# A change to a kernel

A Trainium2 kernel in raw Bass. Each change is traced through the code before it is run; then its result is given, and at the end why.

## The inputs

From the reference program:

~~~python
kernel_name = 'mk_perceiver_d1_seqx_r4_9e3074'
~~~

The reference program's inputs, by name, type and shape:

~~~text
x: float32 [4, 256, 256]
ctx_512: float32 [4, 4096, 128]
L0_xattn_Wq: float32 [256, 256]
L0_xattn_Wkv: float32 [512, 128]
L0_xattn_Wo: float32 [256, 256]
L0_attn_in_proj_w: float32 [1024, 256]
L0_attn_conv_w: float32 [512, 1, 4]
L0_attn_conv_b: float32 [512]
L0_attn_x_proj_w: float32 [48, 512]
L0_attn_dt_proj_w: float32 [512, 16]
L0_attn_dt_proj_b: float32 [512]
L0_attn_A_log: float32 [512, 16]
L0_attn_D: float32 [512]
L0_attn_out_proj_w: float32 [256, 512]
L0_ffn_w_gate: float32 [1024, 256]
L0_ffn_w_up: float32 [1024, 256]
L0_ffn_w_down: float32 [256, 1024]
~~~

## The kernel

This version passes the check below. Parts that the changes do not touch are left out, as marked.

~~~python
from contextlib import ExitStack
import concourse.bass as bass
from concourse import mybir
F32 = mybir.dt.float32
BF16 = mybir.dt.bfloat16
ALU = mybir.AluOpType
ACT = mybir.ActivationFunctionType
AX_X = mybir.AxisListType.X
P = 128
B = 4
NQ = 256
NK = 4096
D = 256
DL = 128
NH = 16
DH = D // NH
QT = NQ // P
DT = D // P
KT = NK // P
NC = NK // 512
HG = P // DH
HT = NH // HG
STEPS = KT // 4
UNITS = QT * NC
LEAD = 6
PARTS_K = (0, 0, 0, 1, 1, 2)
PARTS_Q = (0, 1, 2, 0, 1, 0)
SROWS = len(PARTS_K) * DH
MROWS = SROWS + 2
VW = DH + 1
K_ON_POOL = (0, 1, 2, 3, 12, 13, 14, 15)
K_ON_VECTOR = tuple(h for h in range(NH) if h not in K_ON_POOL)
RING = 4
EPS = 1e-5
SPACING = 3.65
E = 2 * D
ET = E // P
NS = 16
NX = 3 * NS
FI = 1024
FT = FI // P
ROUND = 1.5 * 2.0 ** 23
NLN = 3
VSTEPS = 124
NWEIGHTS = 11
LOADS = 2 * len(PARTS_K) * 16
def _timetable():
    banks, jobs = {}, {}
    def bank(h, s, *use):
        banks.setdefault((h, s), []).append(use)
    def job(h, s, *what):
        jobs.setdefault((h, s), []).append(what)
    for h in range(NH):
        bank(h, 0, "K", h)
        job(h, 1, "K_sub", h)
        job(h, 3 if h in K_ON_POOL else 1, "K_mid", h)
        bank(h, 1, "proj", h, 0)
        bank(h, 3, "proj", h, 1)
        bank(h, 5, "V", h)
    job(0, 4, "take_residual")
    job(0, 5, "norm_stats", "mix")
    job(0, 6, "norm_ln", "mix")
    job(0, 7, "norm_rows", "mix")
    bank(1, 0, "xnT", "mix")
    for i, at in enumerate([(1, 2), (1, 4), (1, 7), (2, 2)]):
        bank(*at, "in", i)
    at = iter([(1, 3), (1, 5), (1, 4), (1, 6), (1, 7), (2, 0), (2, 1), (2, 2)])
    for tap in range(4):
        for half in range(2):
            job(*next(at), "tap", tap, half)
    job(2, 4, "silu")
    bank(2, 7, "xproj")
    bank(3, 2, "dt", 0)
    bank(3, 2, "dt", 1)
    job(3, 3, "softplus_nabs")
    job(3, 4, "softplus_exp")
    job(3, 5, "softplus_u")
    job(3, 6, "softplus_ln")
    job(3, 7, "softplus_sum")
    job(4, 3, "start_y")
    for n in range(NS):
        T = 35 + int(SPACING * n)
        job(T // 8, T % 8, "decay", n, 0)
        job((T + 1) // 8, (T + 1) % 8, "decay", n, 1)
        job((T + 1) // 8, (T + 1) % 8, "state", n, 0)
        job((T + 2) // 8, (T + 2) % 8, "state", n, 1)
    job(9, 6, "norm_stats", "att")
    job(9, 7, "norm_ln", "att")
    job(10, 1, "norm_rows", "att")
    bank(10, 4, "xnT", "att")
    bank(11, 4, "q", 0)
    bank(11, 7, "q", 1)
    job(12, 7, "q_parts", 0)
    job(13, 0, "q_parts", 1)
    job(11, 6, "gate_y")
    bank(12, 2, "mixout", 0)
    bank(12, 4, "mixout", 1)
    job(12, 5, "norm_stats", "ffn")
    job(12, 6, "norm_ln", "ffn")
    job(12, 7, "norm_rows", "ffn")
    job(13, 0, "x_scale")
    job(13, 1, "quantise_x", 0)
    job(13, 2, "quantise_x", 1)
    bank(13, 4, "xqT")
    for t, at in enumerate((((13, 6), (13, 7), (14, 0), (14, 2), (14, 0), (14, 3), (14, 3), (14, 4), (14, 5), (14, 7), (15, 1)),
                            ((14, 2), (14, 6), (14, 4), (15, 0), (14, 7), (15, 1), (15, 1), (15, 2), (15, 3), (15, 5), (15, 7)))):
        bank(*at[0], "gate", t, 0)
        bank(*at[1], "up", t, 0)
        bank(*at[2], "gate", t, 1)
        bank(*at[3], "up", t, 1)
        job(*at[4], "h_max", t, 0)
        job(*at[5], "h_max", t, 1)
        job(*at[6], "h_scale", t)
        job(*at[7], "quantise_h", t, 0)
        job(*at[8], "quantise_h", t, 1)
        bank(*at[9], "hT", t)
        bank(*at[10], "down", t)
    for h in range(NH):
        bank(h, 6 if h < NH - 1 else 7, "max", h)
    return banks, jobs
BANKS, JOBS = _timetable()
MIXER = ("in", "xproj", "dt", "mixout", "xqT", "gate", "up", "hT", "down")
MIXER_JOBS = ("take_residual", "tap", "silu", "softplus_nabs", "softplus_exp", "softplus_u", "softplus_ln",
              "softplus_sum", "start_y", "decay", "state", "gate_y", "x_scale", "quantise_x", "h_max",
              "h_scale", "quantise_h")
SETUP, AFTER = "setup", "after"
def beside(h, s):
    return BANKS.get((h, s), []) + JOBS.get((h, s), [])
def _order(table, keep=lambda what: True):
    return [what for h in range(NH) for s in range(STEPS) for what in table.get((h, s), ()) if keep(what)]
K_FIRST = [(0, c) for c in range(NC)] + [(1, c) for c in range(3)]
def k_unit(h):
    return (1, h + 3, 0) if h < 5 else (0, h - 5, 1) if h < 13 else (1, h - 13, 1)
def v_unit(h):
    return (1, h, 0) if h < NC else (0, h - NC, 1)
USES_FIRST = [("xnT", "att"), ("q", 0), ("q", 1)]
for _i in range(len(K_FIRST)):
    USES_FIRST += [("K", _i)] + ([("V", _i)] if _i < NC else []) + ([("sums",)] if _i == 3 else [])
USES_FIRST += [("max", NH - 1)]
USES = _order(BANKS)
USES_LAST = [("proj", 0, 0), ("proj", 0, 1), ("xnT", "mix")] + _order(BANKS, lambda u: u[0] in MIXER)
LAST = [("proj", 0, 0), ("proj", 0, 1)]
# ... lines 143 to 145 left out
NF, NU = len(USES_FIRST), len(USES)
assert NF % 2 == 0 and NU % 2 == 0
IN_FIRST = {u: i + 1 for i, u in enumerate(USES_FIRST)}
IN_ROUND = {u: i + 1 for i, u in enumerate(USES)}
IN_LAST = {u: i + 1 for i, u in enumerate(USES_LAST)}
def is_(b, part):
    return isinstance(b, str) and b == part
def bank_uses(b):
    return IN_ROUND if not isinstance(b, str) else IN_FIRST if b == SETUP else IN_LAST
def nth_use(b, use):
    if isinstance(b, str):
        i = IN_FIRST[use] if b == SETUP else IN_LAST[use]
        return (i - 1) % 2, (0 if b == SETUP else (NF + B * NU) // 2) + (i + 1) // 2
    i = IN_ROUND[use]
    return (i - 1) % 2, b * (NU // 2) + (NF // 2 + (i + 1) // 2)
def nth(b, per, n, first=0):
    if isinstance(b, str):
        return n if b == SETUP else B * per + first + n
    return b * per + (first + n)
def build(nc, x, ctxT, wqT, wkT, wvT, woR, winT, conv_w, conv_b, xprojT, dtwT, dtb, A_log, Dw, woutT,
          wgT, wuT, wdT, ident, out):
    es = ExitStack()
    with es:
        def sb(name, shape, dt=F32):
            return es.enter_context(nc.sbuf_tensor(name, shape, dt))
        def sem(name):
            return es.enter_context(nc.semaphore(name))
        def flat(t):
            return t[:, :, :].rearrange("p a b -> p (a b)")
# ... lines 175 to 184 left out
        id_f = sb("id_f", [P, P])
        id_b = sb("id_b", [P, P], BF16)
        wg_q = sb("wg_q", [P, DT, FI], BF16)
        wu_q = sb("wu_q", [P, DT, FI], BF16)
        wd_q = sb("wd_q", [P, FT, D], BF16)
        wsum = sb("wsum", [P, 3])
        wmean = sb("wmean", [P, 3])
        winv = sb("winv", [P, 3])
        gscale = sb("gscale", [P, 1])
        x_next = sb("x_next", [P, QT, D])
        xa = sb("xa", [P, QT, D])
        xm = sb("xm", [P, QT, D])
        x2 = xm
        xn = sb("xn", [P, QT, D])
        xnT = sb("xnT", [P, DT, NQ])
        stats = sb("stats", [P, QT, 6])
        mv = sb("mv", [P, QT, 2])
        ve = sb("ve", [P, QT])
        lnv = sb("lnv", [P, QT])
        rstd = sb("rstd", [P, QT])
        nt = sb("nt", [P, QT])
        qpart = sb("qpart", [P, 3, HT, NQ], BF16)
        kpart = sb("kpart", [P, 3, HT, NK], BF16)
        krest = sb("krest", [P, 512])
        ctx_c = sb("ctx_c", [DL, 2, 512])
        v_all = sb("v_all", [P, NH, KT, VW])
        kp = sb("kp", [P, RING, NK], BF16)
        qp = sb("qp", [P, RING, NQ], BF16)
        wo_s = sb("wo_s", [P, 2, D + 1])
        prob = sb("prob", [P, 2, 4 * NQ])
        oT = sb("oT", [P, 2, NQ])
        ones_f = oT[:, 0, 0:P]
        mx = sb("mx", [P, 2, QT, NC])
        negm = sb("negm", [P, QT])
        mrow = sb("mrow", [P, QT, MROWS], BF16)
        rsum = sb("rsum", [P, QT])
        xbuf = sb("xbuf", [P, ET * (NQ + 3)])
        xpad = xbuf[:, :].rearrange("p (a b) -> p a b", a=ET)
        dBu = xbuf[:, 0:ET * NQ].rearrange("p (a b) -> p a b", a=ET)
        qrest = xbuf[:, 0:HT * NQ].rearrange("p (a b) -> p a b", a=HT)
        zs = sb("zs", [P, ET, NQ])
        xc = sb("xc", [P, ET, NQ])
        y_s = xc
        delta = sb("delta", [P, ET, NQ])
        u_s = sb("u_s", [P, ET, NQ])
        wbuf = sb("wbuf", [P, 4 * E])
        win_s = wbuf[:, :].rearrange("p (a b) -> p a b", a=DT)
        dA = wbuf[:, 0:ET * NQ].rearrange("p (a b) -> p a b", a=ET)
        hs = wbuf[:, ET * NQ:].rearrange("p (a b) -> p a b", a=ET)
# ... lines 234 to 236 left out
        inputs = (dBu, prob[:, 0, :].rearrange("p (a b) -> p a b", a=ET))
# ... lines 238 to 258 left out
        ps_s = es.enter_context(nc.psum_tensor("ps_s", [P, 2, 512], F32))
        ps_m = es.enter_context(nc.psum_tensor("ps_m", [P, 3, 512], F32))
        ps_o = es.enter_context(nc.psum_tensor("ps_o", [P, 512], F32))
        misc = [es.enter_context(nc.psum_tensor(f"misc{k}", [P, 512], F32)) for k in range(2)]
        misc_b = [m[:, :].bitcast(BF16) for m in misc]
        bcd = nc.dram_tensor("bc_scratch", [2 * NS, NQ], F32, kind="Internal").ap()
        s_w = sem("weights_loaded")
        s_raw = sem("ffn_weights_loaded")
        s_cst = sem("ones_set")
        s_tot = sem("weight_sums_ready")
        s_tern = sem("ternary_weights_ready")
        s_alog = sem("exp_a_log_ready")
        s_x = sem("x_loaded")
        s_taken = sem("residual_taken")
        s_win = sem("in_proj_loaded")
        s_dtw = sem("dt_proj_loaded")
        s_ctx = {"K": sem("ctx_for_k_loaded"), "V": sem("ctx_for_v_loaded")}
        s_slot = [sem(f"head_slot{i}_loaded") for i in range(RING)]
        s_wo = [sem("wo_even_loaded"), sem("wo_odd_loaded")]
        s_xfull = [sem("misc_bank0_filled"), sem("misc_bank1_filled")]
        s_xfree = [sem("misc_bank0_read"), sem("misc_bank1_read")]
        s_v = sem("vector_step")
        s_var = {k: sem(f"variance_{k}") for k in ("att", "mix", "ffn")}
        s_ln = {k: sem(f"log_variance_{k}") for k in ("att", "mix", "ffn")}
        s_rstd = {k: sem(f"rstd_{k}") for k in ("att", "mix", "ffn")}
        s_xn = {k: sem(f"normalised_{k}") for k in ("att", "mix", "ffn")}
        s_kr = sem("k_less_hi_on_pool_ready")
        s_khi = sem("k_hi_ready_for_vector")
        s_kmid = sem("k_mid_ready")
        s_klo = sem("k_lo_ready")
        s_q = sem("q_parts_ready")
        s_m = sem("pass1_scores_ready")
        s_red = sem("pass1_scores_reduced")
        s_mrow = sem("maximum_ready")
        s_s = sem("pass2_scores_ready")
        s_exp = sem("exp_done")
        s_pv = sem("pv_done")
        s_oT = sem("head_sums_copied")
        s_tap = sem("convolution_taps")
        s_conv = sem("taps_added")
        s_silu = sem("silu_ready")
        s_nabs = sem("minus_abs_ready")
        s_se = sem("softplus_exp_ready")
        s_su = sem("softplus_u_ready")
        s_sl = sem("softplus_log_ready")
        s_sr = sem("softplus_terms_ready")
        s_du = sem("delta_times_x_ready")
        s_y0 = sem("y_started")
        s_bcw = sem("bc_stored")
        s_B = [sem("b_even_loaded"), sem("b_odd_loaded")]
        s_C = [sem("c_even_loaded"), sem("c_odd_loaded")]
        s_dA = sem("decay_ready")
        s_dBu = sem("input_ready")
        s_scan = sem("states_ready")
        s_hc = sem("states_times_c_ready")
# ... lines 314 to 320 left out
        def fill_wait(eng, b, use):
            k, n = nth_use(b, use)
            if not isinstance(n, int) or n > 1:
                eng.wait_ge(s_xfree[k], n - 1)
        def full_wait(eng, b, use):
            k, n = nth_use(b, use)
            eng.wait_ge(s_xfull[k], n)
        def free_wait(eng, b, use):
            k, n = nth_use(b, use)
            eng.wait_ge(s_xfree[k], n)
        def slot_loads(b, h):
            return nth(b, NH // RING * LOADS, (h // RING + 1) * LOADS)
        block = es.enter_context(nc.Block())
        @block.sync
        def _(sp):
            def load_head(h, which=range(len(PARTS_K))):
                slot, t, r = h % RING, (h % NH) // HG, (h % HG) * DH
                for i in which:
                    rows = slice(i * DH, (i + 1) * DH)
                    sp.dma_start(kp[rows, slot, :], kpart[r:r + DH, PARTS_K[i], t, :]).then_inc(s_slot[slot], 16)
                    sp.dma_start(qp[rows, slot, :], qpart[r:r + DH, PARTS_Q[i], t, :]).then_inc(s_slot[slot], 16)
            def load_ctx(batch, kind, c):
                src = ctxT[0:1] if isinstance(batch, int) else ctxT[bass.ds(batch, 1)]
                sp.dma_start(ctx_c[:, "KV".index(kind), :],
                             src[:, :, c * 512:(c + 1) * 512].rearrange("a p n -> (a p) n")).then_inc(s_ctx[kind], 16)
            def load_wo(h):
                sp.dma_start(wo_s[:, (h + 1) % 2, :], woR[h % NH]).then_inc(s_wo[(h + 1) % 2], 16)
            def load_bc(n, which="BC"):
                for k, s_k in enumerate((s_B, s_C)):
                    if "BC"[k] in which:
                        row = bcd[k * NS + n:k * NS + n + 1, :]
                        sp.dma_start(bc[:, n % 2, k, :], row.broadcast_to([P, NQ])).then_inc(s_k[n % 2], 16)
            def rows_of(t):
                return t.rearrange("a (t p) d -> p (a t) d", p=P)
            def mixer_side(b, what, dst):
# ... lines 356 to 358 left out
                if what == ("dt", 0):
                    free_wait(sp, b, ("xproj",))
                    sp.dma_start(bcd, dbc[NS:NX, :]).then_inc(s_bcw, 16)
                if what == ("dt", 1):
                    sp.wait_ge(s_bcw, nth(b, 16, 16))
                    load_bc(0)
                    load_bc(1)
                if what[0] == "decay" and 1 <= what[1] < NS - 1 and what[2]:
                    sp.wait_ge(s_dBu, nth(b, NS, what[1]))
                    load_bc(what[1] + 1, "B")
                if what[0] == "state" and 1 <= what[1] < NS - 1 and what[2]:
                    n = what[1] + 1
                    sp.wait_ge(s_hc, nth(b, NS, n - 1))
                    load_bc(n, "C")
                if what == ("down", QT - 1):
                    free_wait(sp, b, ("down", QT - 1))
                    sp.dma_start(rows_of(dst), x2[:, :, :]).then_inc(s_out, 16)
            sp.sem_inc(s_out, 16)
# ... lines 377 to 389 left out
                    load_ctx(0, "KV"[i % 2], K_FIRST[i + 2][1])
            load_ctx(0, "V", v_unit(0)[1])
            load_ctx(0, "K", k_unit(0)[1])
            sp.wait_ge(s_klo, NC)
            sp.wait_ge(s_q, QT)
            sp.wait_ge(s_tern, 1)
            for h in range(RING - 1):
                load_head(h)
            with sp.Fori(0, B) as b:
                following = sp.snap((b + 1) % B)
                before = sp.snap((b + (B - 1)) % B)
                for h in range(NH):
                    free_wait(sp, b, ("proj", max(h - 1, 0), 1))
                    load_wo(h)
                    for s in range(STEPS):
                        if s == 0:
                            sp.wait_ge(s_s, nth(b, 2 * NH * STEPS, 2 * h * STEPS + 1))
                            sp.sem_inc(s_gap, 1)
                            if h + RING - 1 == HG:
                                sp.wait_ge(s_klo, nth(b, NH, 5, len(K_FIRST)))
                                sp.sem_inc(s_gap, 1)
                            if h + RING - 1 == NH:
                                sp.wait_ge(s_klo, nth(b, NH, 13, len(K_FIRST)))
                                sp.sem_inc(s_gap, 1)
                                sp.wait_ge(s_q, nth(b, QT, QT, QT))
                                sp.sem_inc(s_gap, 1)
                        if 1 <= s <= len(PARTS_K):
                            load_head(h + RING - 1, [s - 1])
                        for what in beside(h, s):
                            if what[0] in ("K", "V"):
                                unit = k_unit if what[0] == "K" else v_unit
                                _, c, later = unit((h + 1) % NH)
                                full_wait(sp, b, what)
                                load_ctx(following if later or h + 1 == NH else b, what[0], c)
                            if what == ("norm_stats", "mix"):
                                sp.wait_ge(s_taken, nth(b, 1, 1))
                                sp.dma_start(x_next[:, :, :], rows_of(x[bass.ds(following, 1)])).then_inc(s_x, 16)
                            mixer_side(b, what, out[bass.ds(before, 1)])
            for what in LAST:
                mixer_side(AFTER, what, out[B - 1:B])
            sp.wait_ge(s_out, (B + 2) * 16)
        @block.tensor
        def _(pe):
            mm = nc.tensor.matmul
            def transpose_rows(src, ident_t, dst):
                for d in range(DT):
                    for t in range(QT):
                        last = nc.tensor.transpose(dst[:, d * NQ + t * P:d * NQ + (t + 1) * P],
                                                   src[:, t, d * P:(d + 1) * P], ident_t[:, :])
                return last
            def pass1(b, U):
                h, u = U // UNITS, U % UNITS
                slot = h % RING
                if u == 0:
                    pe.wait_ge(s_slot[slot], slot_loads(b, h))
                if not is_(b, SETUP) and U < UNITS + LEAD + 3:
                    pe.wait_ge(s_red, nth(b, NH * UNITS, UNITS + LEAD))
                elif not is_(b, SETUP) or U >= 3:
                    pe.wait_ge(s_red, nth(b, NH * UNITS, U - 2))
                t, c = u // NC, u % NC
                mm(ps_m[:, U % 3, :], qp[0:SROWS, slot, t * P:(t + 1) * P], kp[0:SROWS, slot, c * 512:(c + 1) * 512],
                   start=True, stop=True).then_inc(s_m, 1)
            def pass2(b, h, s, half):
                slot, i = h % RING, 2 * (h * STEPS + s) + half
                if s == 0 and half == 0:
                    if h:
                        free_wait(pe, b, ("max", h - 1))
                    else:
                        pe.wait_ge(s_xfree[1], b * (NU // 2) + NF // 2)
                if i != 1:
                    pe.wait_ge(s_exp, nth(b, 2 * NH * STEPS, max(i - 1, 0), 1))
                for j in range(2):
                    k = 4 * s + 2 * half + j
# ... lines 463 to 465 left out
            def pv(b, T):
                h, s = (T - 1) // STEPS % NH, (T - 1) % STEPS
                pe.wait_ge(s_exp, nth(b, 2 * NH * STEPS, 2 * T, 1))
                if s == 0:
                    pe.wait_ge(s_oT, nth(b, NH, h + 1))
                for j in range(4):
                    last = mm(ps_o[32 * j:32 * j + VW, 0:NQ], v_all[:, h, 4 * s + j, :],
                              prob[:, s % 2, j * NQ:(j + 1) * NQ], start=(s == 0), stop=(s == STEPS - 1))
                last.then_inc(s_pv, 1)
            def fill(b, use):
# ... lines 476 to 490 left out
                if kind == "V":
                    t = 0 if is_(b, SETUP) else v_unit(use[1])[0]
                    buf = use[1] % 2 if is_(b, SETUP) else 1
                    if not is_(b, SETUP):
                        pe.wait_ge(s_ctx["V"], nth(b, 16 * NH, 16 * (use[1] + 1), 16 * (len(K_FIRST) // 2)))
                    fill_wait(pe, b, use)
                    for j in range(4):
                        last = mm(ps_x[:, j * P:(j + 1) * P], ctx_c[:, buf, j * P:(j + 1) * P],
                                  wv_s[:, t * P:(t + 1) * P], start=True, stop=True)
                if kind == "max":
                    pe.wait_ge(s_mrow, 1 if is_(b, SETUP) else nth(b, NH, use[1] + 2))
                    fill_wait(pe, b, use)
# ... lines 503 to 515 left out
                if kind == "q":
                    free_wait(pe, b, ("xnT", "att"))
                    fill_wait(pe, b, use)
                    for d in range(DT):
                        last = mm(ps_x[:, 0:NQ], wq_s[:, d, use[1] * P:(use[1] + 1) * P], xnT[:, d, :],
                                  start=(d == 0), stop=(d == DT - 1))
                if kind == "in":
                    if use[1] == 0:
                        pe.wait_ge(s_win, nth(b, 16, 16))
                        free_wait(pe, b, ("xnT", "mix"))
                    fill_wait(pe, b, use)
                    for j in range(2):
# ... lines 528 to 536 left out
                if kind == "dt":
                    if use[1] == 0:
                        pe.wait_ge(s_dtw, nth(b, 16, 16))
                        free_wait(pe, b, ("xproj",))
                    fill_wait(pe, b, use)
                    for j in range(2):
# ... lines 543 to 556 left out
                if kind in ("gate", "up"):
                    w, t, c = (wg_q if kind == "gate" else wu_q), use[1], use[2]
                    if kind == "gate" and t == 0 and c == 0:
                        free_wait(pe, b, ("xqT",))
                    fill_wait(pe, b, use)
                    for d in range(DT):
# ... lines 563 to 569 left out
                if kind == "down":
                    free_wait(pe, b, ("hT", use[1]))
                    fill_wait(pe, b, use)
                    for i in range(FT):
                        last = mm(ps_x[:, 0:D], f_hT[:, i, :], wd_q[:, i, :], start=(i == 0), stop=(i == FT - 1))
                last.then_inc(s_xfull[k], 1)
            def sum_states(n):
                pe.wait_ge(s_hc, nth(AFTER, NS, n + 1))
                for half in range(2):
                    last = mm(ps_s[:, half, :], id_f[:, :], flat(states[n % 2])[:, half * E:(half + 1) * E],
                              start=(n == 0), stop=(n == NS - 1))
                last.then_inc(s_y, 1)
# ... lines 582 to 595 left out
            with pe.Fori(0, B) as b:
                for h in range(NH):
                    for s in range(STEPS):
                        T = h * STEPS + s
# ... lines 600 to 613 left out
        def _(act):
            f = nc.scalar.activation
            def exp_step(b, s, T):
                for half in range(2):
                    i = 2 * T + half
                    act.wait_ge(s_s, nth(b, 2 * NH * STEPS, i + 1))
                    f(prob[:, s % 2, half * 512:(half + 1) * 512], ps_s[:, i % 2, :], ACT.Exp).then_inc(s_exp, 1)
            def copy_sums(b, h):
                act.wait_ge(s_pv, nth(b, NH * STEPS, h * STEPS + 1))
                f(oT[:, h % 2, :], ps_o[:, 0:NQ], ACT.Copy).then_inc(s_oT, 1)
            def work(b, what):
# ... lines 625 to 628 left out
                if kind == "K":
# ... lines 630 to 635 left out
                    if not is_(b, SETUP) and what[1] in (5, 13):
                        act.wait_ge(s_slot[3], slot_loads(b, what[1] + 2))
                    if is_(b, SETUP) or what[1] in K_ON_POOL:
                        f(rest_of[what[1] % 2 if is_(b, SETUP) else 0][:, :], ps_x[:, :], ACT.Copy)
# ... lines 640 to 642 left out
                if kind == "V":
                    t, c = (0, what[1]) if is_(b, SETUP) else v_unit(what[1])[:2]
                    full_wait(act, b, what)
                    f(v_all[:, t * HG:(t + 1) * HG, 4 * c:4 * c + 4, 0:DH].rearrange("p h j d -> p j h d"),
                      ps_x[:, :].rearrange("p (j h d) -> p j h d", j=4, h=HG), ACT.Copy).then_inc(x_free, 1)
                if kind == "max":
                    full_wait(act, b, what)
                    f(qp[SROWS:MROWS, (what[1] + 1) % RING, :], px_b[SROWS:MROWS, 0:NQ], ACT.Copy).then_inc(x_free, 1)
                if kind == "norm_ln":
                    k = what[1]
# ... lines 653 to 659 left out
                if kind == "q":
                    if what[1] == 0 and not is_(b, SETUP):
                        act.wait_ge(s_scan, nth(b, 2 * NS, 2 * NS))
                    full_wait(act, b, what)
                    f(qrest[:, what[1], :], ps_x[:, 0:NQ], ACT.Copy, scale=DH ** -0.5).then_inc(x_free, 1)
                if kind == "in":
                    i = what[1]
# ... lines 667 to 669 left out
                if kind == "tap":
                    tap, half = what[1:]
                    if tap == 0:
                        free_wait(act, b, ("in", half))
                    if tap == 3 and half == 0:
                        act.wait_ge(s_conv, nth(b, 3, 1))
                    dst = (xc, delta, u_s, delta)[tap]
# ... lines 677 to 680 left out
                if kind == "silu":
                    act.wait_ge(s_conv, nth(b, 3, 3))
                    f(xc[:, :, :], xc[:, :, :], ACT.Silu).then_inc(s_silu, 1)
                    free_wait(act, b, ("in", 3))
                    f(zs[:, :, :], zs[:, :, :], ACT.Silu).then_inc(s_silu, 1)
                    nc.scalar.preload_act_table_set("natural_log_exp_and_others")
# ... lines 687 to 701 left out
                if kind == "decay":
# ... lines 703 to 705 left out
                    if n >= bufs:
                        act.wait_ge(s_scan, nth(b, 2 * NS, 2 * (n - bufs) + half + 1))
                    elif n == 0 and half == 0:
                        act.wait_ge(s_y0, nth(b, 1, 1))
                    for e in (2 * half, 2 * half + 1):
# ... lines 711 to 715 left out
                if kind == "gate":
                    cols = slice(what[2] * 512, (what[2] + 1) * 512)
                    full_wait(act, b, what)
                    f(f_relu[:, cols], ps_x[:, :], ACT.Relu).then_inc(x_free, 1)
                    free_wait(act, b, what)
                    f(f_sq[:, cols], f_relu[:, cols], ACT.Square).then_inc(s_sq, 1)
                if kind == "hT":
# ... lines 723 to 729 left out
                work(SETUP, use)
            with act.Fori(0, B) as b:
                for h in range(NH):
                    for s in range(STEPS):
                        exp_step(b, s, h * STEPS + s)
                        if s == 0:
                            copy_sums(b, h)
                        for what in beside(h, s):
                            work(b, what)
            copy_sums(AFTER, 0)
            for what in LAST:
                work(AFTER, what)
        @block.gpsimd
        def _(pool):
            g = nc.gpsimd
            def input_of(b, n):
                pool.wait_ge(s_B[n % 2], nth(b, NS // 2 * 16, (n // 2 + 1) * 16))
                bufs = 2 if is_(b, AFTER) else 1
                if n >= bufs:
                    pool.wait_ge(s_scan, nth(b, 2 * NS, 2 * (n - bufs) + 2))
                g.tensor_tensor(inputs[n % bufs][:, :, :], u_s[:, :, :], bc[:, n % 2, 0:1, :].broadcast_to([P, ET, NQ]),
                                ALU.mult).then_inc(s_dBu, 1)
            def work(b, what):
                kind = what[0]
                if kind == "K_sub" and not is_(b, SETUP) and what[1] in K_ON_POOL:
                    t, c = k_unit(what[1])[:2]
                    free_wait(pool, b, ("K", what[1]))
                    g.tensor_tensor(krest[:, :], krest[:, :], kpart[:, 0, t, c * 512:(c + 1) * 512],
                                    ALU.subtract).then_inc(s_kr, 1)
                if kind == "K_mid":
                    t, c = K_FIRST[what[1]] if is_(b, SETUP) else k_unit(what[1])[:2]
                    cols = slice(c * 512, (c + 1) * 512)
                    pool.wait_ge(s_kmid, nth(b, NH, what[1] + 1, len(K_FIRST)))
                    rest = rest_of[what[1] % 2 if is_(b, SETUP) else 0]
                    g.tensor_tensor(kpart[:, 2, t, cols], rest[:, :], kpart[:, 1, t, cols], ALU.subtract).then_inc(s_klo, 1)
                if is_(b, AFTER) and kind in ("tap", "softplus_sum", "gate_y"):
                    return
                if kind == "tap" and what[1] and what[2]:
                    tap = what[1]
                    pool.wait_ge(s_tap, nth(b, 8, 2 * tap + 2))
                    if tap > 1:
                        pool.wait_ge(s_conv, nth(b, 3, tap - 1))
                    src = (None, delta, u_s, delta)[tap]
                    g.tensor_tensor(flat(xc), flat(xc), flat(src), ALU.add).then_inc(s_conv, 1)
                if kind == "softplus_sum":
                    pool.wait_ge(s_sr, nth(b, 1, 1))
                    g.tensor_tensor(flat(delta), flat(delta), flat(hs), ALU.subtract).then_inc(s_du, 1)
                    pool.wait_ge(s_du, nth(b, 2, 1))
                    g.tensor_tensor(flat(u_s), flat(delta), flat(xc), ALU.mult).then_inc(s_du, 1)
                if kind == "start_y":
                    pool.wait_ge(s_du, nth(b, 2, 2))
                    input_of(b, 0)
                if kind == "state" and what[2]:
                    n = what[1]
                    h_n = states[n % 2]
                    if n + 1 < NS:
                        input_of(b, n + 1)
                    if is_(b, AFTER):
                        return
                    pool.wait_ge(s_C[n % 2], nth(b, NS // 2 * 16, (n // 2 + 1) * 16))
                    pool.wait_ge(s_scan, nth(b, 2 * NS, 2 * n + 2))
                    g.tensor_tensor(h_n[:, :, :], h_n[:, :, :], bc[:, n % 2, 1:2, :].broadcast_to([P, ET, NQ]),
                                    ALU.mult).then_inc(s_hc, 1)
                    pool.wait_ge(s_hc, nth(b, NS, n + 1))
                    if n:
                        pool.wait_ge(s_y, nth(b, NS, n))
                    else:
                        pool.wait_ge(s_y0, nth(b, 1, 1))
                    g.tensor_tensor(flat(y_s), flat(y_s), flat(h_n), ALU.add).then_inc(s_y, 1)
                if kind == "gate_y":
                    pool.wait_ge(s_y, nth(b, NS, NS))
                    pool.wait_ge(s_silu, nth(b, 2, 2))
                    g.tensor_tensor(flat(y_s), flat(y_s), flat(zs), ALU.mult).then_inc(s_yz, 1)
            g.memset(ones_f[:, :], 1.0).then_inc(s_cst, 1)
            for i in range(len(K_FIRST)):
                work(SETUP, ("K_mid", i))
            pool.wait_ge(s_tern, 1)
            pool.wait_ge(s_klo, len(K_FIRST))
            g.memset(kp[96:128, :, :], 1.0).then_inc(s_cst, 1)
            pool.wait_ge(s_cst, 2)
            with pool.Fori(0, B) as b:
                for h in range(NH):
                    for s in range(STEPS):
                        for what in beside(h, s):
                            work(b, what)
            for what in LAST:
                work(AFTER, what)
        @block.vector
        def _(dve):
            v = nc.vector
            chain = [0]
            base = [0]
            def link(ins):
                chain[0] += 1
                ins.then_inc(s_v, 1)
                dve.wait_ge(s_v, base[0] + chain[0])
            def reduce_unit(b, U):
                h, u = U // UNITS, U % UNITS
                dve.wait_ge(s_m, nth(b, NH * UNITS, U + 1))
                v.tensor_reduce(mx[:, h % 2, u // NC, u % NC:u % NC + 1], ps_m[:, U % 3, :], AX_X, ALU.max).then_inc(s_red, 1)
                if u == UNITS - 1:
                    head_max(b, h)
            def head_max(b, h):
                dve.wait_ge(s_red, nth(b, NH * UNITS, (h + 1) * UNITS))
                link(v.tensor_reduce(negm[:, :], mx[:, h % 2, :, :], AX_X, ALU.max, negate=True))
                if h >= 2:
                    full_wait(dve, b, ("max", h - 2))
                elif h == 1:
                    dve.wait_ge(s_xfull[1], b * (NU // 2) + NF // 2)
                link(v.tensor_copy(mrow[:, :, SROWS], negm[:, :]))
                v.tensor_tensor(mrow[:, :, SROWS + 1], negm[:, :], mrow[:, :, SROWS], ALU.subtract).then_inc(s_mrow, 1)
            def quantise(src, dst, scale):
                link(v.tensor_scalar(src, src, scale, ROUND, ALU.mult, ALU.add))
                link(v.tensor_scalar(src, src, ROUND - 128.0, ROUND + 127.0, ALU.max, ALU.min))
                return v.tensor_scalar(dst, src, -ROUND, None, ALU.add)
            def norm_stats(b, k):
# ... lines 846 to 848 left out
                if k == "ffn":
                    free_wait(dve, b, ("mixout", QT - 1))
                for t in range(QT):
                    last = v.bn_stats(stats[:, t, :], src[:, t, :])
# ... lines 853 to 858 left out
            def norm_rows(b, k):
# ... lines 860 to 864 left out
                link(v.tensor_tensor(rstd[:, :], rstd[:, :], nt[:, :], ALU.mult))
                if k == "att" and not is_(b, SETUP):
                    full_wait(dve, b, ("xnT", "mix"))
                if k == "ffn" and not is_(b, AFTER):
                    full_wait(dve, b, ("xnT", "att"))
                if k == "ffn" and is_(b, AFTER):
                    full_wait(dve, b, ("xnT", "mix"))
                for t in range(QT):
                    last = v.tensor_scalar(xn[:, t, :], src[:, t, :], mv[:, t, 0:1], rstd[:, t:t + 1],
                                           ALU.subtract, ALU.mult)
                return last
            def work(b, what):
# ... lines 877 to 885 left out
                if kind == "take_residual":
                    free_wait(dve, b, ("proj", 0, QT - 1))
                    dve.wait_ge(s_out, nth(b, 16, 0, 16))
                    link(v.tensor_copy(flat(xm), flat(xa)))
# ... lines 890 to 900 left out
                if kind == "x_scale":
                    dve.wait_ge(s_xn["ffn"], nth(b, 1, 1))
                    link(v.tensor_reduce(f_am[:, :], xn[:, :, :], AX_X, ALU.max, apply_absolute_value=True))
                    link(v.tensor_scalar(f_am[:, :], f_am[:, :], EPS, None, ALU.max))
                    link(v.reciprocal(f_s[:, :], f_am[:, :]))
                    link(v.tensor_scalar(f_s[:, :], f_s[:, :], 127.0, None, ALU.mult))
                if kind == "quantise_x":
                    t = what[1]
                    last = quantise(xn[:, t, :], f_q[:, t, :], f_s[:, t:t + 1])
                    if t == QT - 1:
                        last.then_inc(s_q8, 1)
                        link(v.tensor_tensor(f_c[:, :], f_am[:, :], f_am[:, :], ALU.mult))
                        link(v.tensor_tensor(f_c[:, :], f_c[:, :], f_am[:, :], ALU.mult))
                        link(v.tensor_scalar(f_c[:, :], f_c[:, :], gscale[:, 0:1], None, ALU.mult))
                if kind == "K_sub" and (is_(b, SETUP) or what[1] not in K_ON_POOL):
                    t, c = K_FIRST[what[1]] if is_(b, SETUP) else k_unit(what[1])[:2]
                    hi = kpart[:, 0, t, c * 512:(c + 1) * 512]
                    if is_(b, SETUP):
                        free_wait(dve, b, ("K", what[1]))
                        rest = rest_of[what[1] % 2]
                        link(v.tensor_tensor(rest[:, :], rest[:, :], hi, ALU.subtract))
                    else:
                        k = nth_use(b, ("K", what[1]))[0]
                        dve.wait_ge(s_khi, nth(b, NH - len(K_ON_POOL), K_ON_VECTOR.index(what[1]) + 1))
                        v.tensor_tensor(krest[:, :], misc[k][:, :], hi, ALU.subtract).then_inc(s_xfree[k], 1)
                        free_wait(dve, b, ("K", what[1]))
                if kind == "K_mid":
                    t, c = K_FIRST[what[1]] if is_(b, SETUP) else k_unit(what[1])[:2]
                    if not is_(b, SETUP) and what[1] in K_ON_POOL:
                        dve.wait_ge(s_kr, nth(b, len(K_ON_POOL), K_ON_POOL.index(what[1]) + 1))
                    rest = rest_of[what[1] % 2 if is_(b, SETUP) else 0]
                    v.tensor_copy(kpart[:, 1, t, c * 512:(c + 1) * 512], rest[:, :]).then_inc(s_kmid, 1)
                if kind == "q_parts":
                    t = what[1]
                    if not is_(b, SETUP):
                        dve.wait_ge(s_slot[(NH - 1) % RING], slot_loads(b, NH - 1))
                    free_wait(dve, b, ("q", t))
                    link(v.tensor_copy(qpart[:, 0, t, :], qrest[:, t, :]))
                    link(v.tensor_tensor(qrest[:, t, :], qrest[:, t, :], qpart[:, 0, t, :], ALU.subtract))
                    link(v.tensor_copy(qpart[:, 1, t, :], qrest[:, t, :]))
                    v.tensor_tensor(qpart[:, 2, t, :], qrest[:, t, :], qpart[:, 1, t, :], ALU.subtract).then_inc(s_q, 1)
                if kind == "softplus_nabs":
                    free_wait(dve, b, ("dt", 1))
                    v.scalar_tensor_tensor(u_s[:, :, :], delta[:, :, :], -1.0, delta[:, :, :], ALU.mult, ALU.min).then_inc(s_nabs, 1)
                if kind == "softplus_u":
                    dve.wait_ge(s_se, nth(b, 1, 1))
                    v.tensor_scalar(hs[:, :, :], u_s[:, :, :], 1.0, None, ALU.add).then_inc(s_su, 1)
                if kind == "softplus_sum":
                    dve.wait_ge(s_sl, nth(b, 1, 1))
                    link(v.scalar_tensor_tensor(hs[:, :, :], hs[:, :, :], -1.0, u_s[:, :, :], ALU.add, ALU.subtract))
                    link(v.scalar_tensor_tensor(delta[:, :, :], delta[:, :, :], 0.0, dA[:, :, :], ALU.max, ALU.add))
                    v.memset(dA[:, :, 0:1], 0.0).then_inc(s_sr, 1)
                    if is_(b, AFTER):
                        v.memset(decays[1][:, :, 0:1], 0.0)
                        v.tensor_tensor(flat(delta), flat(delta), flat(hs), ALU.subtract).then_inc(s_du, 1)
                        dve.wait_ge(s_du, nth(b, 2, 1))
                        v.tensor_tensor(flat(u_s), flat(delta), flat(xc), ALU.mult).then_inc(s_du, 1)
                if kind == "tap" and is_(b, AFTER) and what[1] and what[2]:
                    tap = what[1]
                    dve.wait_ge(s_tap, nth(b, 8, 2 * tap + 2))
# ... lines 961 to 963 left out
                    v.tensor_tensor(flat(xc), flat(xc), flat(src), ALU.add).then_inc(s_conv, 1)
                if kind == "gate_y" and is_(b, AFTER):
                    dve.wait_ge(s_y, nth(b, NS, NS))
                    link(v.tensor_tensor(flat(y_s), flat(y_s), ps_s[:, :, :].rearrange("p a b -> p (a b)"), ALU.add))
# ... lines 968 to 974 left out
                if kind == "state":
# ... lines 976 to 983 left out
                    v.tensor_tensor_scan(flat(h_n)[:, span], flat(decays[n % bufs])[:, span],
                                         flat(inputs[n % bufs])[:, span], 0.0,
                                         ALU.mult, ALU.add).then_inc(s_scan, 1)
                    if half and is_(b, AFTER):
                        dve.wait_ge(s_C[n % 2], nth(b, NS // 2 * 16, (n // 2 + 1) * 16))
                        dve.wait_ge(s_scan, nth(b, 2 * NS, 2 * n + 2))
                        v.tensor_tensor(h_n[:, :, :], h_n[:, :, :], bc[:, n % 2, 1:2, :].broadcast_to([P, ET, NQ]),
                                        ALU.mult).then_inc(s_hc, 1)
                if kind == "mixout":
# ... lines 993 to 1003 left out
                if kind == "h_max":
                    t, c = what[1:]
                    free_wait(dve, b, ("up", t, c))
                    link(v.tensor_reduce(f_hm2[:, t, c:c + 1], f_h[:, c * 512:(c + 1) * 512], AX_X, ALU.max,
                                         apply_absolute_value=True))
                if kind == "h_scale":
                    tt = slice(what[1], what[1] + 1)
                    link(v.tensor_reduce(f_hm[:, tt], f_hm2[:, what[1], :], AX_X, ALU.max))
                    link(v.tensor_scalar(f_hm[:, tt], f_hm[:, tt], f_c[:, tt], EPS, ALU.mult, ALU.max))
                    link(v.reciprocal(f_m[:, tt], f_hm[:, tt]))
                    link(v.tensor_scalar(f_m[:, tt], f_m[:, tt], f_c[:, tt], 127.0, ALU.mult, ALU.mult))
                    link(v.tensor_scalar(f_os[:, tt], f_hm[:, tt], wmean[:, 2:3], 1.0 / 127.0, ALU.mult, ALU.mult))
                if kind == "quantise_h":
                    t, c = what[1:]
                    cols = slice(c * 512, (c + 1) * 512)
                    if t and c == 0:
                        full_wait(dve, b, ("hT", t - 1))
                    quantise(f_h[:, cols], f_hq[:, cols], f_m[:, t:t + 1]).then_inc(s_hq, 1)
# ... lines 1022 to 1037 left out
            for t in range(QT):
                work(SETUP, ("q_parts", t))
            for i in range(len(K_FIRST)):
                work(SETUP, ("K_sub", i))
# ... lines 1042 to 1048 left out
                if i == 4:
                    full_wait(dve, SETUP, ("sums",))
                    sums = nth_use(SETUP, ("sums",))[0]
                    v.tensor_scalar(wmean[:, :], misc[sums][:, 0:3], 1.0 / (FI * D), EPS, ALU.mult,
                                    ALU.max).then_inc(s_xfree[sums], 1)
                    free_wait(dve, SETUP, ("sums",))
                    link(v.reciprocal(winv[:, :], wmean[:, :]))
                    link(v.tensor_tensor(gscale[:, :], wmean[:, 0:1], wmean[:, 0:1], ALU.mult))
# ... lines 1057 to 1068 left out
            with dve.Fori(0, B) as b:
                base[0] = b * VSTEPS + before
                for h in range(NH):
                    for s in range(STEPS):
                        T = h * STEPS + s
# ... lines 1074 to 1084 left out
def kernel(**inputs):
# ... lines 1086 to 1089 left out
    def rows(w, n):
        return np.ascontiguousarray(w.reshape(n, P, -1).transpose(1, 0, 2))
# ... lines 1092 to 1118 left out
    aps = {k: nc.dram_tensor(f"in_{k}", w.shape, mybir.dt.from_np(w.dtype), kind="ExternalInput").ap()
           for k, w in arrays.items()}
    out = nc.dram_tensor("out_0", (B, NQ, D), F32, kind="ExternalOutput").ap()
# ... lines 1122 to 1125 left out
~~~

## The check

Each version is built for the chip and then run in the instruction-level simulator with its race detector on. The run must end, and the outputs must be finite and agree with the reference within bounds. A version can fail by a data race, a semaphore race, a deadlock, NaN or inf, wrong values, a read of memory that it has not written, or a refusal by the build. The simulator fills memory that was never written with NaN and refuses most reads of bytes that still belong to an earlier tile. The race detector takes semaphore waits and drains, with what follows from them, as order. Queue order serves between TensorE's matmuls and transposes, except in the row-tile case below; on another engine it does not order a compute instruction's write after an earlier compute instruction's read, whatever the distance. It also counts as data races, when nothing orders them, two engines on one PSUM bank and 32-partition quadrant, reads included; two matmuls from different row tiles of one tiling mode into one bank and quadrant; and two Pool instructions in which different Q7 cores both read or both write the same 16 partitions, the cores being counted from each operand's start partition. A wait on an engine's compute instruction covers its earlier compute instructions. Most reads of SBUF or PSUM bytes last written under another tensor's name are refused, padding included.

## Change 1, to the kernel above

~~~diff
--- before.py
+++ after.py
@@ -41,7 +41,7 @@
 FT = FI // P
 ROUND = 1.5 * 2.0 ** 23
 NLN = 3
-VSTEPS = 124
+VSTEPS = 118
 NWEIGHTS = 11
 LOADS = 2 * len(PARTS_K) * 16
 def _timetable():
@@ -90,8 +90,7 @@
     bank(10, 4, "xnT", "att")
     bank(11, 4, "q", 0)
     bank(11, 7, "q", 1)
-    job(12, 7, "q_parts", 0)
-    job(13, 0, "q_parts", 1)
+    job(12, 7, "q_parts")
     job(11, 6, "gate_y")
     bank(12, 2, "mixout", 0)
     bank(12, 4, "mixout", 1)
@@ -286,6 +285,7 @@
         s_khi = sem("k_hi_ready_for_vector")
         s_kmid = sem("k_mid_ready")
         s_klo = sem("k_lo_ready")
+        s_qs = sem("q_split_step")
         s_q = sem("q_parts_ready")
         s_m = sem("pass1_scores_ready")
         s_red = sem("pass1_scores_reduced")
@@ -411,7 +411,7 @@
                             if h + RING - 1 == NH:
                                 sp.wait_ge(s_klo, nth(b, NH, 13, len(K_FIRST)))
                                 sp.sem_inc(s_gap, 1)
-                                sp.wait_ge(s_q, nth(b, QT, QT, QT))
+                                sp.wait_ge(s_q, nth(b, 1, 1, QT))
                                 sp.sem_inc(s_gap, 1)
                         if 1 <= s <= len(PARTS_K):
                             load_head(h + RING - 1, [s - 1])
@@ -751,6 +751,17 @@
                                 ALU.mult).then_inc(s_dBu, 1)
             def work(b, what):
                 kind = what[0]
+                if kind == "q_parts":
+                    pool.wait_ge(s_slot[(NH - 1) % RING], slot_loads(b, NH - 1))
+                    free_wait(pool, b, ("q", 0))
+                    free_wait(pool, b, ("q", 1))
+                    g.tensor_tensor(qpart[:, 0, :, :], qrest[:, :, :], qrest[:, :, :], ALU.max).then_inc(s_qs, 1)
+                    pool.wait_ge(s_qs, nth(b, 3, 1))
+                    g.tensor_tensor(qrest[:, :, :], qrest[:, :, :], qpart[:, 0, :, :], ALU.subtract).then_inc(s_qs, 1)
+                    pool.wait_ge(s_qs, nth(b, 3, 2))
+                    g.tensor_tensor(qpart[:, 1, :, :], qrest[:, :, :], qrest[:, :, :], ALU.max).then_inc(s_qs, 1)
+                    pool.wait_ge(s_qs, nth(b, 3, 3))
+                    g.tensor_tensor(qpart[:, 2, :, :], qrest[:, :, :], qpart[:, 1, :, :], ALU.subtract).then_inc(s_q, 1)
                 if kind == "K_sub" and not is_(b, SETUP) and what[1] in K_ON_POOL:
                     t, c = k_unit(what[1])[:2]
                     free_wait(pool, b, ("K", what[1]))
@@ -930,10 +941,8 @@
                         dve.wait_ge(s_kr, nth(b, len(K_ON_POOL), K_ON_POOL.index(what[1]) + 1))
                     rest = rest_of[what[1] % 2 if is_(b, SETUP) else 0]
                     v.tensor_copy(kpart[:, 1, t, c * 512:(c + 1) * 512], rest[:, :]).then_inc(s_kmid, 1)
-                if kind == "q_parts":
+                if kind == "q_parts" and is_(b, SETUP):
                     t = what[1]
-                    if not is_(b, SETUP):
-                        dve.wait_ge(s_slot[(NH - 1) % RING], slot_loads(b, NH - 1))
                     free_wait(dve, b, ("q", t))
                     link(v.tensor_copy(qpart[:, 0, t, :], qrest[:, t, :]))
                     link(v.tensor_tensor(qrest[:, t, :], qrest[:, t, :], qpart[:, 0, t, :], ALU.subtract))
~~~

### Trace

1. Hunks in order.
- `VSTEPS` 124 → 118: sets `base[0] = b * VSTEPS + before` for `s_v`.
- `_timetable`: two `q_parts` jobs at (12,7) and (13,0) become one at (12,7), now the tuple `("q_parts",)`.
- A new semaphore `s_qs`.
- SP's wait at h=13 becomes `nth(b, 1, 1, QT)` on `s_q`.
- Pool gains four `tensor_tensor` over `qrest` (fp32, in `xbuf`) and `qpart` (bf16), with waits on `s_slot[3]` and on the misc banks.
- Vector's `q_parts` is kept for SETUP only; its in-loop slot wait goes.

2. `VSTEPS`. The Vector branch has three `link` calls per t (copy, subtract, copy); its fourth instruction increments `s_q`. Two t give 6 links removed per round, and 124 − 6 = 118. The SETUP links are still counted in `before`. The chain's targets therefore stay reachable and exact.

3. `s_q` values. SETUP: Vector increments twice, and SP waits for `QT` = 2. In the loop Pool increments once per round, so SP's wait is b + 3: b=0 gives 3, b=2 gives 5, b=3 gives 6, against totals 3, 5 and 6. Could Pool's increment meet SP's setup wait for 2? Pool's first q work waits on `s_slot[3]` = 4·LOADS, loads which SP issues only after that wait. No other increment can satisfy it early.

4. `s_qs` values. Three increments per round, waits at 3b+1, 3b+2, 3b+3, all on Pool. The second op reads `qpart[0]` and overwrites `qrest` after the first has completed; the third reads the new `qrest` after the second; the fourth reads `qpart[1]` after the third. Every Pool RAW and WAR here has a wait, which the Trainium skill's GPSIMD page requires between Q7 cores only where a different core's bytes are read; here each op runs on partitions 0–127 from partition 0, so the split does not shift either.

5. Operands. `qpart[:, 0, :, :]` and `qrest[:, :, :]` are both [128, 2, 256] in SBUF, with no PSUM. Existing Pool code already writes bf16 `kpart` from fp32 operands. That page's engine table lists max among the elementwise operations, only as slower on Pool. `max(q, q)` rounded to bf16 is the same value as a copy, so the hi/mid/lo split is unchanged.

6. Tuple shape. `("q_parts",)` has no `what[1]`. Vector's branch tests `is_(b, SETUP)` before using it; SP compares whole tuples or tests `what[0]` first in the printed lines. One-element tuples such as `("silu",)` already pass through `beside`. The heads of several `work` functions are left out.

7. Source of `qrest`. ACT writes it with `f(qrest[:, what[1], :], ...).then_inc(x_free, 1)`, and Pool waits `free_wait` for both ("q",0) and ("q",1). Were older readers of `dBu`, which shares these bytes, finished? ACT waits `s_scan` ≥ 2·NS per round before q 0, and Pool's wait inherits it.

8. Overwrite of `qpart` against SP's loads. Head 15 is loaded at h=12, s=1..6, into slot 3. Pool waits `slot_loads(b, 15)`: in round 0 that is 4·LOADS, and slot 3 has received heads 3, 7, 11, 15, exactly 4·LOADS. All twelve DMAs of head 15 have landed. But slot 2's head 14, loaded at h=11, also reads `qpart`; does slot 3 cover it? DMA completion is not FIFO per issuing engine. The old Vector code had head 14 through its `s_m` waits; Pool has none.

9. Follow head 14. In-loop pass 1 starts at U = UNITS + LEAD = 22 and, at two units per step, step T handles 22+2T and 23+2T. Head 14 begins at U=224, T=101, which is (12,5). There PE waits `s_slot[2]`. In the same step it fills V 12, and SP does `full_wait(sp, b, ("V", 12))` at s=5, before issuing `load_head(15, [5])` at s=6. Pool's slot wait needs that last part. So V 12 full → SP → last load → Pool carries the head 14 wait, provided PE's fill follows the step's first pass-1 call. PE's step body is left out, so that placement is not seen. This is the tightest order in the change.

10. Heads 12 and 13. Head 13 starts at U=208, T=93, which is (11,5); the ("q",1) fill is at (11,7). PE passed both slot waits before that fill, and Pool's `free_wait` on q 1 inherits them through ACT.

11. Next readers and writers. SP loads head 16 (next round's head 0) at h=13 only after `s_q`, which sits on Pool's final op and covers its earlier ones. PE waits that slot at U=256, T=117. ACT's next round of "in" and q writes into `xbuf` come after PE work beyond that point. Pool's own next `dBu` write, at (4,3), follows `s_du` waits downstream of the same chain. Whether FFN buffers defined in left-out lines share `xbuf` is not visible, so no finding rests on it.

12. Removed Vector waits: the slot 3 wait and `free_wait` on q. Which later Vector writes leaned on them? `K_mid` 13 writes `kpart[:, 1, 1, 0:512]` while head 15 could still be loading; it waits `s_kr`, from Pool's `K_sub` 13, which waits for ACT's K 13 copy, and ACT does `act.wait_ge(s_slot[3], slot_loads(b, what[1] + 2))` for head 15. That order survives. Vector's link to PE's q reads remains through `s_m`, since the pass-1 units reduced by then come after the q fills.

13. Deadlock. Pool at (12,7) needs ACT's q copies from h=11 and SP's loads from h=12. SP's stop at h=13 first needs `s_klo` for K 12, which Pool finishes at (12,3), before q_parts, then `s_q`. Nothing Pool waits for lies behind SP's h=13 wait. The later K 13 on Pool follows q_parts, and q_parts depends on nothing from it. No cycle appears.

14. Weighing. Counts, values and Pool ordering agree. The riskiest new access is Pool's write of `qpart[:, 0]` against head 14's loads; `full_wait(sp, b, what)` for V 12, ahead of head 15's last part, closes it if PE's step order is as the unit numbers suggest. Hidden aliases of `xbuf` are the other residue. The forecast is a pass, with a data race as the alternative.

Verdict before the run: it passes the check (chance of passing: 66 in 100).

### Result

The version was refused by the build.

~~~text
AssertionError: tensor_tensor on nc.gpsimd: max with in0 dt.float32, in1 dt.float32 and out dt.bfloat16 has no Pool-engine datapath: with a floating-point out the Pool engine runs only pow, or add, subtract and mult on floating-point inputs (neuron-cc: NCC_IBIR766 "the Pool engine only supports pow/add/subtract/mult for float TensorTensor", or NCC_IXCG966 / NCC_IXCG083 when in0 is a 32- or 64-bit integer); use nc.vector.tensor_tensor
  line 1131, in kernel: build(nc, **aps, out=out)
  line 742, in build: @block.gpsimd
  line 825, in _: work(b, what)
  line 758, in work: g.tensor_tensor(qpart[:, 0, :, :], qrest[:, :, :], qrest[:, :, :], ALU.max).then_inc(s_qs, 1)
~~~

## Trying a fix

The message names `max` with both inputs float32 and a bfloat16 output: with a floating-point output, Pool's `tensor_tensor` runs only pow, add, subtract and mult. Its line is the first operation of the new Pool `q_parts`, `qpart[:, 0, :, :]` from `qrest[:, :, :]` twice. The change moved Vector's `tensor_copy` to Pool and spelled it as `max(q, q)`. Step 5 of the trace held that form to be available. The third operation, which writes `qpart[:, 1, :, :]`, has the same operation and dtypes and would be refused next. The two subtracts are of a listed kind, as is Pool's existing `K_mid`. A repair that keeps the split on Pool has to supply the float32 to bfloat16 rounding there without `tensor_tensor`'s `max`. A Pool `tensor_copy` states just that, keeps the split on Pool as intended, and leaves all four increments and the waits unchanged.

~~~diff
--- before.py
+++ after.py
@@ -756,9 +756,9 @@
                     free_wait(pool, b, ("q", 0))
                     free_wait(pool, b, ("q", 1))
-                    g.tensor_tensor(qpart[:, 0, :, :], qrest[:, :, :], qrest[:, :, :], ALU.max).then_inc(s_qs, 1)
+                    g.tensor_copy(qpart[:, 0, :, :], qrest[:, :, :]).then_inc(s_qs, 1)
                     pool.wait_ge(s_qs, nth(b, 3, 1))
                     g.tensor_tensor(qrest[:, :, :], qrest[:, :, :], qpart[:, 0, :, :], ALU.subtract).then_inc(s_qs, 1)
                     pool.wait_ge(s_qs, nth(b, 3, 2))
-                    g.tensor_tensor(qpart[:, 1, :, :], qrest[:, :, :], qrest[:, :, :], ALU.max).then_inc(s_qs, 1)
+                    g.tensor_copy(qpart[:, 1, :, :], qrest[:, :, :]).then_inc(s_qs, 1)
                     pool.wait_ge(s_qs, nth(b, 3, 3))
                     g.tensor_tensor(qpart[:, 2, :, :], qrest[:, :, :], qpart[:, 1, :, :], ALU.subtract).then_inc(s_q, 1)
~~~

Both refused operations are gone, and a copy into bfloat16 gives the rounding that Vector's copies gave. Each copy touches the same bytes and increments `s_qs` once, so three steps per round and the waits stay exact. The build refusal may have hidden a race: a left-out FFN buffer sharing `xbuf`, or the order of head 14's loads before Pool's write of `qpart`. Both rest on unprinted lines, so a pass is likely, not certain. Chance of passing: 74 in 100.

The patched version passed the check.

The run confirms that a Pool `tensor_copy` from `qrest` to `qpart` builds and that the patched version passes the whole check; it was not run on a chip. The two replaced lines were run together, so neither is proven alone. The patch cures the fault and gives up nothing of the change: the split stays on Pool with the same waits and increments. The races that the forecast feared, which rested on unprinted lines, did not show.

## Why change 1 failed

The rule comes from the message: with a floating-point output, Pool's `tensor_tensor` runs only pow, or add, subtract and mult on floating-point inputs. The build stops there, before any wait or value matters. Before the change both roundings were `v.tensor_copy` calls on Vector, so no `tensor_tensor` operation had to stand in for a copy.

On a chip. The build refuses this version, so no program exists and nothing reaches a chip.

The trace in hindsight. Step 5 went wrong. It accepted max because the "engine table lists max among the elementwise operations, only as slower on Pool". The Trainium skill's GPSIMD page does name add, mul and max there, but the row is advice on speed and says nothing of which operation and dtype combinations build; the message is narrower and decides.

Step 5 also leaned on "Existing Pool code already writes bf16 `kpart` from fp32 operands". That is not quite so: the line uses `ALU.subtract`, and its second input, `kpart[:, 1, t, cols]`, is bf16. It shows a bf16 output on Pool, but neither max nor a pair of fp32 inputs. Listing the operations of the Pool `tensor_tensor` calls in the printed kernel gives only `ALU.mult`, `ALU.subtract` and `ALU.add`. The two `ALU.max` calls were therefore without precedent on that engine and deserved a doubt in the forecast.

The counts recheck: six links removed, `s_q` targets of b + 3, heads 13, 14 and 16 starting at steps 93, 101 and 117. The ordering the trace called tightest, in step 9, is unchanged in the patched version, which passed.

To carry over. When arithmetic moves from Vector to Pool, check each operation together with its input and output dtypes against what Pool accepts: with a floating-point output, `tensor_tensor` there takes only pow, or add, subtract and mult on floating-point inputs.
